# A change to a kernel

A Trainium2 kernel in raw Bass. Each change is traced through the code before it is run; then its result is given, and at the end why.

## The inputs

The reference program's inputs, by name, type and shape:

~~~text
x: float32 [8, 256, 256]
ctx_1024: float32 [8, 77, 256]
mask_Bx1xSxS2_ff1: float32 [8, 1, 256, 77]
g_xattn: float32 [1]
g_ffn: float32 [1]
L0_xattn_wq_w: float32 [256, 256]
L0_xattn_wq_b: float32 [256]
L0_xattn_wk_w: float32 [256, 256]
L0_xattn_wk_b: float32 [256]
L0_xattn_wv_w: float32 [256, 256]
L0_xattn_wv_b: float32 [256]
L0_xattn_wo_w: float32 [256, 256]
L0_xattn_wo_b: float32 [256]
L0_ffn_router_w: float32 [256, 4]
L0_ffn_router_b: float32 [4]
L0_ffn_w1: float32 [4, 256, 1024]
L0_ffn_w3: float32 [4, 256, 1024]
L0_ffn_w2: float32 [4, 1024, 256]
~~~

## The kernel

This version passes the check below. Parts that the changes do not touch are left out, as marked.

~~~python
from contextlib import ExitStack
import numpy as np
import concourse.bass as bass
from concourse import mybir
from concourse.alu_op_type import AluOpType as ALU
ACT = mybir.ActivationFunctionType
F32 = mybir.dt.float32
F32R = mybir.dt.float32r
BF16 = mybir.dt.bfloat16
I32 = mybir.dt.int32
U32 = mybir.dt.uint32
AX = mybir.AxisListType
P = 128
B, SQ, D = 8, 256, 256
SK = 77
H, DH = 16, 16
E, F, TOP = 4, 1024, 2
T = B * SQ
NT = T // P
QT = SQ // P
DC = D // P
HG = H // DC
HR = HG // 2
RT = HR * DH
GK = HG * SK
BK = 4 * SK
NC = -(-GK // P)
# ... lines 28 to 39 stand in the diff
TH = TILE // P
HALF = TILE // 2
FULLS = T * TOP // TILE
HALVES = E - 1
SLOTS = FULLS + HALVES
CAP = T + TILE
GROUPED_ROWS = E * CAP + (E - 1) * TILE
ROW = D + 8
STEPS = T // TILE
# ... lines 49 to 52 left out
RW = 64
FULL = [GB * SQ * TOP * (g + 1) // TILE - E + 1 for g in range(NG - 1)]
TAKEN = [0] + FULL + [FULLS, SLOTS]
EARLY = len(FULL)
# ... lines 57 to 60 left out
TURNS = [(i, c) for i in range(GN) for c in range(DC)]
PIECES = [TURNS[j:j + 3] for j in range(0, len(TURNS), 3)]
# ... lines 63 to 76 stand in the diff
    slot = np.arange(SLOTS)
    two = np.arange(2 * E)
# ... lines 79 to 92 stand in the diff
        def sem(name):
            return keep.enter_context(nc.semaphore(name))
        xall = sb("xall", [P, NT, D])
# ... lines 96 to 107 stand in the diff
        slot_no, slot_row = (line[:, 2 * E * E + STEPS + i * SLOTS:2 * E * E + STEPS + (i + 1) * SLOTS] for i in range(2))
        tail = line[:, 2 * E * E + STEPS + 2 * SLOTS:]
# ... lines 110 to 116 left out
        shared = sb("shared", [P, B * H * VH])
        ctxT = sb("ctxT", [P, DC, B * SK])
        tokens = sb("tokens", [P, NT, 4], I32)
        earlier = sb("earlier", [P, P], BF16)
# ... lines 121 to 141 left out
        one_row = sb("one_row", [P, P])
# ... lines 143 to 160 left out
        owner_no = sb("owner_no", [P, SLOTS])
        start_no = sb("start_no", [P, SLOTS])
        rows_out = shared[:, 0:2 * GN * ROW].rearrange("p (a t n) -> p a t n", a=2, t=GN)
        xn2T = ctxT[:].rearrange("p c n -> p (c n)")[:, 0:DC * GN * P].rearrange("p (j n) -> p j n", n=P)
# ... lines 165 to 177 stand in the diff
        rstd1 = sb("rstd1", [P, NT])
        mean_off = sb("mean_off", [P, NT])
        lowest = sb("lowest", [P, NS, HG])
        rden = sb("rden", [P, HG])
        ctxn = sb("ctxn", [P, 2, QT, H, DH])
        ctxnT = sb("ctxnT", [P, DC, SQ])
        meta = sb("meta", [P, 2, TH, ROW - D])
        att = ExitStack()
        kT = sb("kT", [P, DC, B * SK], stack=att)
# ... lines 187 to 203 stand in the diff
        xt_hi = sb("xt_hi", [P, 2, DC, TILE], F32R)
        xt_lo = sb("xt_lo", [P, 2, DC, TILE], F32R)
        act_g = sb("act_g", [P, 2, TILE])
        w2_hi = sb("w2_hi", [P, 2, 2, D], F32R)
# ... lines 208 to 210 left out
        y_out = sb("y_out", [P, 2, TH, D])
        inner = sb("inner", [P, NB, P])
# ... lines 213 to 242 stand in the diff
        exp_done, turned, turned_copied = sem("exp_done"), sem("turned"), sem("turned_copied")
# ... lines 244 to 249 left out
        route_set, rt_step = sem("route_set"), sem("rt_step")
# ... lines 251 to 255 left out
        def wide(ap, n):
            return ap.unsqueeze(1).to_broadcast([ap.shape[0], n, ap.shape[1]])
# ... lines 258 to 269 left out
        def variance2(dve, k):
# ... lines 271 to 273 left out
            for i in range(GN):
                st = dve.bn_aggr(mv2[:, i], stats2[:, i])
            st.then_inc(aggr2_step, 1)
            dve.wait_ge(aggr2_step, k + 1)
            dve.tensor_scalar(vareps2[:], mv2[:, :, 1], EPS, None, ALU.add).then_inc(stat2_done, 1)
        def deviation2(pool, k):
# ... lines 280 to 282 left out
            pool.tensor_tensor(mean_off2[:], mv2[:, :, 0], rstd2[:], ALU.mult).then_inc(rstd2_step, 1)
            pool.wait_ge(rstd2_step, 2 * k + 2)
            pool.tensor_scalar(mean_off2[:], mean_off2[:], -1.0, 0.0, ALU.mult, ALU.add).then_inc(off2_done, 1)
        def norm2(act, k, some):
            act.wait_ge(off2_done, k + 1)
            if k > 1:
                act.wait_ge(scattered[k % 2], 16 * TOP * GN * (k // 2))
            for i in some:
                act.activation(rows_out[:, k % 2, i, 0:D], token_tile(GN * k + i), ACT.Identity,
                               bias=mean_off2[:, i:i + 1], scale=rstd2[:, i:i + 1]).then_inc(norm2_done, 1)
        def turn2(pe, k, j, bank=ps_route):
# ... lines 294 to 298 left out
            for o, (i, c) in enumerate(PIECES[j]):
                mm = pe.transpose(bank[:, o * P:(o + 1) * P], rows_out[:, k % 2, i, c * P:(c + 1) * P], ident)
# ... lines 301 to 307 left out
        def route_product(pe, k, bank=ps_route, tiles=range(GN)):
            pe.wait_ge(x2T_copied, len(PIECES) * (k + 1))
            for i in tiles:
                for c in range(DC):
                    mm = pe.matmul(bank[:, i * RW:(i + 1) * RW], xn2T[:, DC * i + c], rws[:, c, :],
# ... lines 313 to 365 left out
        def gates(pool, k):
            r = ROUTE * k
            pool.wait_ge(inverted, k + 1)
            pool.tensor_scalar(share[:, :, 0], total[:], tanh_g[:, 1:2], 0.0, ALU.mult, ALU.add).then_inc(rt_step, 1)
            pool.wait_ge(rt_step, r + 14)
            pool.tensor_tensor(share[:, :, 1], share[:, :, 0], behind[:], ALU.mult).then_inc(rt_step, 1)
            pool.wait_ge(rt_step, r + 15)
            pool.tensor_tensor(each[:], pick[:], share[:].unsqueeze(3).to_broadcast([P, GN, TOP, E]), ALU.mult).then_inc(rt_step, 1)
        def fill(pool, k):
            pool.wait_ge(rt_step, ROUTE * k + 16)
            if k > 1:
                pool.wait_ge(scattered[k % 2], 16 * TOP * GN * (k // 2))
            pool.tensor_tensor(rows_out[:, k % 2, :, D:D + E], each[:, :, 0], each[:, :, 1], ALU.add).then_inc(rt_step, 1)
            pool.tensor_copy(rows_out[:, k % 2, :, D + E:].bitcast(I32), tokens[:, GN * k:GN * (k + 1)]).then_inc(rt_step, 1)
        def rank(pe, k):
            pe.wait_ge(rt_step, ROUTE * k + 7)
            pe.wait_ge(lg_copied, k + 1)
# ... lines 383 to 389 stand in the diff
                      start=True, stop=False, skip_group_check=True)
            pe.matmul(ps_route[:, 0:GN * E], earlier[:], picks, start=False, stop=False, skip_group_check=True)
            for j in range(1, GN):
                pe.matmul(ps_route[:, j * E:GN * E], ones[:], picks[:, 0:(GN - j) * E], start=False, stop=False, skip_group_check=True)
            for j in range(GN):
                mm = pe.matmul(ps_route[:, GN * E:(GN + 1) * E], ones[:], picks[:, j * E:(j + 1) * E],
                               start=False, stop=(j == GN - 1), skip_group_check=True)
            mm.then_inc(rank_done, 1)
# ... lines 398 to 597 left out
        def unit_weights(e, f):
            return w13[:, bass.ds(e, 1), :, f * P:(f + 1) * P].rearrange("p o c n -> p (o c) n")
        def pair_w2(e, q):
# ... lines 601 to 606 stand in the diff
                def matrix(w):
                    return w.rearrange("(c p) n -> p c n", p=P)
                def load_x(i):
                    b0, b1 = X_PARTS[i]
                    sp.dma_start(xall[:, b0 * QT:b1 * QT, :], x[b0:b1].rearrange("b (t p) d -> p (b t) d", p=P)).then_inc(ld_x[i], 16)
                sp.dma_start(wks[:], matrix(wk)).then_inc(ld_wk, 16)
                for h in range(2):
                    mine = slice(h * BK, (h + 1) * BK)
                    sp.dma_start(ctxT[:, :, mine], matrix(ctx_t)[:, :, mine]).then_inc(ld_ctx[h], 16)
                load_x(0)
                sp.dma_start(wvs[:], matrix(wv)).then_inc(ld_wv, 16)
                load_x(1)
                sp.dma_start(wqs[:], matrix(wq)).then_inc(ld_wq, 16)
# ... lines 620 to 628 stand in the diff
                    sp.dma_start(w2s[:, e], matrix(w2[e])).then_inc(ld_w2, 16)
                sp.dma_start(grouped.rearrange("(k r) n -> k r n", r=TILE), pad_in.unsqueeze(0).to_broadcast([GROUPED_ROWS // TILE, TILE, ROW])).then_inc(padded, 16)
                sp.dma_start(out[T:T + TILE, :], pad_in[:, 0:D]).then_inc(out_begun, 16)
# ... lines 632 to 638 stand in the diff
                        sp.dma_start(xg[:, s], grouped[bass.ds(r, TILE), 0:D].rearrange("(t p) n -> p t n", p=P)).then_inc(x_in[s], 16)
                    sp.wait_ge(x2_done, b + 1)
                    sp.dma_start(out[b * SQ:(b + 1) * SQ, :].rearrange("(t p) d -> p t d", p=P), xall[:, b * QT:(b + 1) * QT, :]).then_inc(out_begun, 16)
                def load_x(s):
                    sp.wait_ge(x_turned, s - 1)
                    if s in TAKEN:
                        i = TAKEN.index(s)
                        sp.wait_ge(handed, HANDED[i])
# ... lines 647 to 663 left out
            def _(act):
                act.dma_start(small[:], small_in).then_inc(ld_small, 16)
                with nc.allow_non_contiguous_dma(reason="biases laid along the partitions"):
# ... lines 667 to 673 stand in the diff
                    if after_first(b):
                        act.wait_ge(xT_done, b)
                    for t in range(QT):
                        act.activation(xn[:, t], xall[:, bass.ds(b * QT + t, 1), :].rearrange("p o d -> p (o d)"), ACT.Identity,
                                       bias=mean_off[:, bass.ds(b * QT + t, 1)], scale=rstd1[:, bass.ds(b * QT + t, 1)]).then_inc(norm_done, 1)
                norm(0)
                act.wait_ge(ld_columns, 16)
# ... lines 681 to 708 left out
                def body(b, first=False, last=False):
# ... lines 710 to 736 left out
                    else:
                        exponent(b, 2, first)
                        if not first:
# ... lines 740 to 745 stand in the diff
                        probT_copy(b, 2, first)
                    exponent(b + 1, 0, False)
                def ending(b):
# ... lines 749 to 755 left out
                    turned2_copy(act, k, 0, ps_scores[0][:, 0])
# ... lines 757 to 766 stand in the diff
                act.wait_ge(mean_off_done, len(X_PARTS))
                for b in range(2, B - 1):
                    body(b)
                body(B - 1, last=True)
                ending(B - 1)
                def weights_hi(v, e, f):
                    if not (isinstance(v, int) and v < NB):
                        act.wait_ge(up_done, v - NB + 1)
                    act.copy(w_hi[:, f % NB], unit_weights(e, f)).then_inc(w_hi_done, 1)
# ... lines 776 to 794 left out
                def scale(s, a, e):
# ... lines 796 to 809 left out
                def slot(s, a):
                    first, last, n = is_slot(s, 0), is_slot(s, SLOTS - 1), tiles_of(s) * P
# ... lines 812 to 885 left out
                act.activation(column_in[:, 0], half[:, 0:DC], ACT.Silu)
                run_slots(slot, short)
            @block.gpsimd
# ... lines 889 to 900 stand in the diff
                    pool.tensor_tensor(rstd1[:, t0:t1], vareps1[:, t0:t1], half[:, t0:t1], ALU.pow).then_inc(rstd_done, 1)
                def keys(b, g):
                    if after_first(b):
                        pool.wait_ge(scores_done, 2 * (NS * (b - 1) + QT * (g + 1)))
                    pool.tensor_tensor(kblock[:, g], wide(kT[:, g, bass.ds(b * SK, SK)], HR),
                                       head_rows.unsqueeze(2).to_broadcast([P, HR, SK]), ALU.mult).then_inc(kblock_done, 1)
                def bias_add(b):
                    pool.wait_ge(norm_done, 2 * b + 2)
                    pool.tensor_tensor(xall[:, bass.ds(b * QT, QT), :], xall[:, bass.ds(b * QT, QT), :], wide(bos, QT),
                                       ALU.add).then_inc(biased, 1)
# ... lines 911 to 914 left out
                def body(b, first=False, last=False):
# ... lines 916 to 931 left out
                        scatter(pool, FINAL[b - 1], COPIES[4:6])
# ... lines 933 to 938 stand in the diff
                        bias_add(b + 1)
                    if b - 1 in FINAL:
                        scatter(pool, FINAL[b - 1], COPIES[6:8])
                    lower(b, 3)
                    if not last:
                        keys(b + 1, 1)
                    if b in FINAL:
                        if last:
                            scatter(pool, FINAL[b], COPIES[1:8])
                        else:
                            bias_add(b + 1)
                            scatter(pool, FINAL[b], COPIES[0:2])
# ... lines 951 to 973 stand in the diff
                body(B - 1, last=True)
# ... lines 975 to 1019 left out
            def _(dve):
                def sums(i, t0, t1):
                    dve.wait_ge(ld_x[i], 16)
                    for t in range(t0, t1):
                        dve.bn_stats(stats1[:, t], xall[:, t]).then_inc(stat_step, 1)
# ... lines 1025 to 1031 left out
                def off_mean(i):
                    t0, t1 = (QT * b for b in X_PARTS[i])
# ... lines 1034 to 1042 left out
                def mask_scores(b, s, first):
                    n = NS * b + s
                    dve.wait_ge(scores_done, 2 * (n + 1))
                    if not first:
                        dve.wait_ge(exp_done, n + 1 - NS)
                    mask_tile = maskt[:, bass.ds(b * QT + s % QT, 1), :].unsqueeze(2).to_broadcast([P, 2, HG // 2, SK])
                    dve.tensor_tensor(score[:, s].rearrange("p (a h) k -> p a h k", a=2),
                                      ps_scores[s % 2][:, :, 0:BK].rearrange("p a (h k) -> p a h k", k=SK),
                                      mask_tile, ALU.mult).then_inc(masked, 1)
                def sink_zeros(b, s):
                    dve.wait_ge(masked, NS * b + s + 1)
                    dve.scalar_tensor_tensor(out=score[:, s], in0=score[:, s], scalar=0.0, in1=score[:, s],
                                             op0=ALU.is_equal, op1=ALU.add).then_inc(soft_step, 1)
                def find_lowest(b, s):
                    dve.wait_ge(soft_step, NS * b + s + 1)
                    dve.tensor_reduce(lowest[:, s], score[:, s], AX.X, ALU.min).then_inc(lowest_found, 1)
                def divide(b, s, first):
# ... lines 1060 to 1063 left out
                    dve.reciprocal(rden[:], ps_av[:, s // QT, :, DH]).then_inc(rden_done, 1)
                def context(b, s):
# ... lines 1066 to 1070 left out
                    dve.tensor_tensor(ctxn[:, b % 2, t, g * HG:(g + 1) * HG, :], ps_av[:, g, :, 0:DH],
                                      rden[:].unsqueeze(2).to_broadcast([P, HG, DH]), ALU.mult).then_inc(ctx_done, 1)
# ... lines 1073 to 1085 stand in the diff
                        if isinstance(b, int) and b == 1:
                            if s < 2:
                                sums(2, NT - 4 + 2 * s, NT - 2 + 2 * s)
                            elif s == 2:
# ... lines 1090 to 1126 left out
                            lag(dve, FOLLOW[b])
                for i in range(2):
# ... lines 1129 to 1167 stand in the diff
                body(1)
                dve.memset(taken, 0.0).then_inc(route_set, 1)
# ... lines 1170 to 1196 left out
                def slot(s, a):
                    last, n = is_slot(s, SLOTS - 1), tiles_of(s) * P
# ... lines 1199 to 1296 left out
            def _(pe):
                def turn_x(b):
# ... lines 1299 to 1304 stand in the diff
                        for t in range(QT):
                            mm = pe.transpose(ps_misc[:, c * SQ + t * P:c * SQ + (t + 1) * P], xn[:, t, c * P:(c + 1) * P], ident)
                    mm.then_inc(xT_done, 1)
                def project_q(b):
                    pe.wait_ge(xT_copied, b + 1)
                    for g in range(DC):
                        for c in range(DC):
# ... lines 1312 to 1325 stand in the diff
                        pe.wait_ge(q_copied, 2 * b + 2)
                    if t == 0:
                        pe.wait_ge(kblock_done, 2 * b + g + 1)
                    if not (first and s < 2):
                        pe.wait_ge(masked, NS * b + s - 1)
                    for i in range(2):
                        mine = slice(i * RT, (i + 1) * RT)
                        pe.matmul(ps_scores[s % 2][:, i, 0:BK], qT[mine, g, t * P:(t + 1) * P],
                                  kblock[mine, g].rearrange("p h k -> p (h k)"), start=True, stop=True).then_inc(scores_done, 1)
                def turn_p(b, s, first):
# ... lines 1336 to 1339 left out
                    for c in range(NC - 1):
                        mm = pe.transpose(ps_probT[:, c * P:(c + 1) * P], prob[:, s % 2, c * P:(c + 1) * P], ident)
                    mm.then_inc(turned, 1)
                def turn_p_end(b, s, first):
# ... lines 1344 to 1346 left out
                    pe.transpose(ps_probT4[0:ROWS[4], :], prob[:, s % 2, 4 * P:4 * P + ROWS[4]], ident).then_inc(turned, 1)
                def attend(b, s, first):
                    n = NS * b + s
# ... lines 1350 to 1359 stand in the diff
                    pe.wait_ge(ctx_done, NS * (b + 1))
                    if last:
                        pe.wait_ge(x2_done, b)
                    else:
                        pe.wait_ge(q_copied, 2 * (b + 3))
                    for g in range(DC):
                        for t in range(QT):
                            mm = pe.transpose(ps_misc[:, g * SQ + t * P:g * SQ + (t + 1) * P],
                                              ctxn[:, b % 2, t, g * HG:(g + 1) * HG, :].rearrange("p h n -> p (h n)"), ident)
                    mm.then_inc(ctxT_done, 1)
                def project_o(b):
                    pe.wait_ge(ctxT_copied, b + 1)
                    for t in range(QT):
                        for g in range(DC):
# ... lines 1374 to 1379 stand in the diff
                        if b - 1 not in BEGIN:
# ... lines 1381 to 1386 left out
                    if not first and not last:
                        turn_x(b + 1)
                    if not first:
                        attend(b - 1, 3, False)
# ... lines 1391 to 1397 stand in the diff
                    if b not in FOLLOW:
# ... lines 1399 to 1413 left out
                    turn_p_end(b, 1, first)
# ... lines 1415 to 1420 stand in the diff
                        project_o(b - 1)
                    if b in BEGIN and not last:
# ... lines 1423 to 1431 left out
                    if last:
                        pe.wait_ge(masked, NS * B)
                        turn2(pe, BEGIN[b], 0, ps_scores[0][:, 0])
                    attend(b, 2, first)
                    if b in BEGIN and not last:
# ... lines 1437 to 1443 stand in the diff
                        if g == 0:
                            pe.wait_ge(ld_ctx[h], 16)
                        for c in range(DC):
                            mm = pe.matmul(ps_scores[g][:, h, 0:4 * SK], wks[:, c, g * P:(g + 1) * P], ctxT[:, c, h * 4 * SK:(h + 1) * 4 * SK],
                                           start=(c == 0), stop=(c == DC - 1))
# ... lines 1449 to 1487 stand in the diff
                    body(b)
                body(B - 1, last=True)
# ... lines 1490 to 1494 left out
                def turn_in(s, a):
# ... lines 1496 to 1498 left out
                    for c in range(DC):
                        for t in range(tiles_of(s)):
                            mm = pe.transpose(ps_x[:, c, t * P:(t + 1) * P], xg[:, a, t, c * P:(c + 1) * P], ident)
                    mm.then_inc(x_turned, 1)
                def up(u, f, a, n):
# ... lines 1504 to 1507 left out
                    for m in range(2):
                        for c in range(DC):
                            wh, wl = (w[:, f % NB, m * DC + c] for w in (w_hi, w_lo))
                            for lhs, rhs in ((wh, xt_hi), (wh, xt_lo), (wl, xt_hi)):
                                mm = pe.matmul(ps_gu[f % NB][:, m, 0:n], lhs, rhs[:, a, c, 0:n], start=(k == 0), stop=(k % (3 * DC) == 3 * DC - 1),
# ... lines 1513 to 1515 left out
                def down(s, f, a):
# ... lines 1517 to 1523 left out
                    for t in range(tiles_of(s)):
                        hh, hl = (h[:, f % NB, t * P:(t + 1) * P] for h in (hid_hi, hid_lo))
                        wh, wl = (w[:, f // 2 % 2, f % 2] for w in (w2_hi, w2_lo))
                        for i, (lhs, w) in enumerate(((hh, wh), (hh, wl), (hl, wh))):
                            mm = pe.matmul(ps_y[a][:, t], lhs, w, start=(f == 0 and t == 0 and i == 0),
# ... lines 1529 to 1605 left out
def kernel(**inputs):
# ... lines 1607 to 1609 left out
    arrays, args = {}, []
# ... lines 1611 to 1618 stand in the diff
        args.append(nc.dram_tensor(f"in_{name}", a.shape, mybir.dt.from_np(a.dtype), kind="ExternalInput").ap())
    result = nc.dram_tensor("out_x", (T + TILE, D), F32, kind="ExternalOutput").ap()
    grouped = nc.dram_tensor("grouped", (GROUPED_ROWS, ROW), F32, kind="Internal").ap()
# ... lines 1622 to 1624 left out
~~~

## The check

Each version is built for the chip and then run in the instruction-level simulator with its race detector on. The run must end, and the outputs must be finite and agree with the reference within bounds. A version can fail by a data race, a semaphore race, a deadlock, NaN or inf, wrong values, a read of memory that it has not written, or a refusal by the build. The simulator fills memory that was never written with NaN and refuses most reads of bytes that still belong to an earlier tile.

## Change 1, to the kernel above

~~~diff
--- before.py
+++ after.py
@@ -28,12 +28,14 @@
 ROWS = [min(P, GK - c * P) for c in range(NC)]
 HEAD0 = [c * P // SK for c in range(NC)]
 VH = DH + 1
-WIDTH = [((c * P + ROWS[c] - 1) // SK - HEAD0[c] + 1) * VH for c in range(NC)]
-VC = max(WIDTH)
+HEADS = [(c * P + ROWS[c] - 1) // SK - HEAD0[c] + 1 for c in range(NC)]
+HS = max(HEADS)
+STRIPS = [(c, h, max(c * P, h * SK), min(c * P + ROWS[c], (h + 1) * SK)) for c in range(NC) for h in range(HEAD0[c], HEAD0[c] + HEADS[c])]
+BY_ACT = 4
 NS = 2 * QT
 FC = F // P
 X_PARTS = ((0, 1), (1, B // 2), (B // 2, B))
-WARM = 14
+WARM = 12
 UNIT = 2.0 ** -30
 EPS = 1e-5
 TILE = 256
@@ -63,14 +65,8 @@
 NB = 4
 AHEAD = 3
 def constants():
-    row = np.arange(NC * P)
     ident = np.eye(P, dtype=np.float32)
     head_rows = (np.arange(P)[:, None] // DH % HR == np.arange(HR)[None]).astype(np.float32)
-    owner = np.zeros((P, NC, VC), np.float32)
-    for c in range(NC):
-        rows, cols = c * P + np.arange(ROWS[c])[:, None], HEAD0[c] * VH + np.arange(WIDTH[c])[None]
-        owner[:ROWS[c], c, :WIDTH[c]] = rows // SK == cols // VH
-    spread = (row[None] % SK == np.arange(SK)[:, None]).astype(np.float32)
     tie = (np.arange(E)[None, :] < np.arange(E)[:, None]).astype(np.float32).ravel()
     until = (np.arange(E)[None, :] <= np.arange(E)[:, None]).astype(np.float32).ravel()
     earlier = (np.arange(P)[:, None] < np.arange(P)[None, :]).astype(np.float32)
@@ -79,14 +75,13 @@
     until_two = (two[None, :] <= two[:, None]).astype(np.float32).ravel()
     to_next = np.where(two[1:] == E, 1 - E, 1)
     line = np.concatenate([tie, until, TILE * np.arange(STEPS), slot, TILE * slot, np.tile(CAP * np.arange(E), 2), until_two, to_next]).astype(np.float32)
-    small = np.concatenate([ident, earlier, np.repeat(line[None], P, 0)], 1)
-    select = np.concatenate([head_rows, owner.reshape(P, NC * VC), np.pad(spread, ((0, P - SK), (0, 0)))], 1)
+    small = np.concatenate([ident, earlier, head_rows, np.repeat(line[None], P, 0)], 1)
     tokens = np.zeros((P, NT, 4), np.int32)
     tokens[:, :, 0] = np.arange(NT)[None, :] * P + np.arange(P)[:, None]
     pad = np.zeros((TILE, ROW), np.int32)
     pad[:, D + E] = T + np.arange(TILE)
-    return {"small": small, "select": select, "tokens": tokens, "pad": pad.view(np.float32)}
-def flamingo_block(nc, x, ctx_t, mask, rows, columns, wq, wk, wv, wo, rw, w1, w3, w2, small_in, select_in, tokens_in, pad_in, out, grouped):
+    return {"small": small, "tokens": tokens, "pad": pad.view(np.float32)}
+def flamingo_block(nc, x, ctx_t, mask, rows, columns, wq, wk, wv, wo, rw, w1, w3, w2, small_in, tokens_in, pad_in, out, grouped):
     with ExitStack() as keep:
         def sb(name, shape, dt=F32, stack=keep):
             return stack.enter_context(nc.sbuf_tensor(name, shape, dt))
@@ -96,12 +91,12 @@
         w13 = sb("w13", [P, E, 2 * DC, F])
         w2s = sb("w2s", [P, E, FC, D])
         tanh_g = sb("tanh_g", [P, 2])
-        row_in = sb("row_in", [P, 2 * D + E + 2])
-        bvs, bos = row_in[:, 0:D], row_in[:, D:2 * D]
-        rbias, gate_in = row_in[:, 2 * D:2 * D + E], row_in[:, 2 * D + E:]
+        row_in = sb("row_in", [P, D + E + 2])
+        bos = row_in[:, 0:D]
+        rbias, gate_in = row_in[:, D:D + E], row_in[:, D + E:]
         rws = sb("rws", [P, DC, RW])
-        small = sb("small", [P, 2 * P + 6 * E * E + STEPS + 2 * SLOTS + 4 * E - 1])
-        ident, earlier_in, line = small[:, 0:P], small[:, P:2 * P], small[:, 2 * P:]
+        small = sb("small", [P, 2 * P + HR + 6 * E * E + STEPS + 2 * SLOTS + 4 * E - 1])
+        ident, earlier_in, head_rows, line = small[:, 0:P], small[:, P:2 * P], small[:, 2 * P:2 * P + HR], small[:, 2 * P + HR:]
         tie = line[:, 0:E * E].rearrange("p (i j) -> p i j", i=E)
         until = line[:, E * E:2 * E * E].rearrange("p (i j) -> p i j", i=E)
         tile_steps = line[:, 2 * E * E:2 * E * E + STEPS]
@@ -165,13 +160,12 @@
         xg = sb("xg", [P, 2, TH, D])
         ps_route = keep.enter_context(nc.psum_tensor("ps_route", [P, 512], F32))
         ps_probT4 = ps_route[:, 384:512]
-        vals_rows = shared[:].rearrange("p (b n) -> p b n", b=B)
-        vals = shared[0:SK].rearrange("p (b n) -> p b n", b=B)
+        vals = shared[0:SK].rearrange("p (h b g n) -> p h b g n", h=HG, b=B, g=DC)
         wks, wvs = xg[:, 0], xg[:, 1]
         wos = sb("wos", [P, DC, D])
-        column_in = sb("column_in", [P, 2, DC])
-        bqs, bks = column_in[:, 0], column_in[:, 1]
-        blank = one_row
+        column_in = sb("column_in", [P, 3, DC])
+        bqs, bks, bvs = column_in[:, 0], column_in[:, 1], column_in[:, 2]
+        blank = sb("blank", [P, 512], F32R)
         stats1 = sb("stats1", [P, NT, 6])
         mv1 = sb("mv1", [P, NT, 2])
         vareps1 = sb("vareps1", [P, NT])
@@ -187,17 +181,13 @@
         wqs = sb("wqs", [P, DC, D], stack=att)
         xn = sb("xn", [P, QT, D], stack=att)
         xnT = sb("xnT", [P, DC, SQ], stack=att)
-        select = sb("select", [P, HR + NC * VC + NC * P], stack=att)
-        head_rows = select[:, 0:HR]
-        owner = select[:, HR:HR + NC * VC].rearrange("p (c n) -> p c n", c=NC)
-        spread = select[:, HR + NC * VC:]
         qT = sb("qT", [P, DC, SQ], stack=att)
         kblock = sb("kblock", [P, DC, HR, SK], stack=att)
         maskt = sb("maskt", [P, NT, SK], stack=att)
         score = sb("score", [P, NS, HG, SK], stack=att)
         prob = sb("prob", [P, 2, HG * SK], stack=att)
         probT = sb("probT", [P, 2, NC, P], stack=att)
-        vblock = sb("vblock", [P, NC, B, DC, VC], stack=att)
+        vblock = sb("vblock", [P, NC, HS, B, DC, VH], stack=att)
         att.close()
         w_hi = sb("w_hi", [P, NB, 2 * DC, P], F32R)
         w_lo = sb("w_lo", [P, NB, 2 * DC, P], F32R)
@@ -213,30 +203,30 @@
         ps_scores = [keep.enter_context(nc.psum_tensor(f"ps_scores{i}", [P, 2, 512], F32)) for i in range(2)]
         ps_probT, ps_wide, ps_misc = (keep.enter_context(nc.psum_tensor(n, [P, 512], F32)) for n in ("ps_probT", "ps_wide", "ps_misc"))
         ps_av = ps_wide[:, 0:DC * HG * VH].rearrange("p (g h n) -> p g h n", g=DC, h=HG)
-        ps_vals = [(ps_probT, ps_route), (ps_scores[1][:, 0], ps_scores[1][:, 1])]
+        ps_vals = [ps_probT, ps_route, ps_wide, ps_misc]
         def halves(bank):
             return bank.rearrange("p (m n) -> p m n", m=2)
         ps_gu = [halves(bank) for bank in (ps_scores[0][:, 0], ps_scores[0][:, 1], ps_scores[1][:, 0], ps_probT[:])]
         ps_x = halves(ps_scores[1][:, 1])
         ps_y = [halves(bank) for bank in (ps_wide[:], ps_misc[:])]
         ld_x = [sem(f"ld_x{i}") for i in range(len(X_PARTS))]
-        ld_small, ld_select, ld_rows, ld_columns, ld_mask = sem("ld_small"), sem("ld_select"), sem("ld_rows"), sem("ld_columns"), sem("ld_mask")
+        ld_small, ld_rows, ld_columns, ld_mask = sem("ld_small"), sem("ld_rows"), sem("ld_columns"), sem("ld_mask")
         ld_ctx = [sem(f"ld_ctx{i}") for i in range(2)]
         ld_wk, ld_wv, ld_wq, ld_wo, ld_rw = sem("ld_wk"), sem("ld_wv"), sem("ld_wq"), sem("ld_wo"), sem("ld_rw")
         ld_tokens, ld_w13, ld_w2 = sem("ld_tokens"), sem("ld_w13"), sem("ld_w2")
         padded, out_begun = sem("padded"), sem("out_begun")
-        cleared = sem("cleared")
+        cleared, rws_cleared, ones_set, vblock_cleared = sem("cleared"), sem("rws_cleared"), sem("ones_set"), sem("vblock_cleared")
         mean_off_done = sem("mean_off_done")
         mask_ready = sem("mask_ready")
         keys_done, keys_copied = sem("keys_done"), sem("keys_copied")
         vals_done, vals_copied = sem("vals_done"), sem("vals_copied")
-        bo_ready = sem("bo_ready")
+        bo_done, bo_ready = sem("bo_done"), sem("bo_ready")
         tanh_done = sem("tanh_done")
         stat_step, aggr_step, stat_done, rstd_done, norm_done = sem("stat_step"), sem("aggr_step"), sem("stat_done"), sem("rstd_done"), sem("norm_done")
         xT_done, xT_copied = sem("xT_done"), sem("xT_copied")
         q_done, q_copied = sem("q_done"), sem("q_copied")
         kblock_done = sem("kblock_done")
-        vspread_done, vblock_done = sem("vspread_done"), sem("vblock_done")
+        ld_vblock = [sem(f"ld_vblock{i}") for i in range(2)]
         ctxT_done, ctxT_copied = sem("ctxT_done"), sem("ctxT_copied")
         biased = sem("biased")
         scores_done, masked, soft_step, lowest_found, lowered = sem("scores_done"), sem("masked"), sem("soft_step"), sem("lowest_found"), sem("lowered")
@@ -383,7 +373,7 @@
             if k:
                 pe.wait_ge(ranked, k)
             else:
-                pe.wait_ge(route_set, 4)
+                pe.wait_ge(route_set, 3)
                 pe.wait_ge(based, 1)
             picks = chosen_b[:].rearrange("p t e -> p (t e)")
             pe.matmul(ps_route[:, 0:(GN + 1) * E].rearrange("p (t e) -> p t e", e=E), one_row[0:1, :], wide(base[0:1, :], GN + 1),
@@ -601,6 +591,13 @@
             return w2s[:, bass.ds(e, 1), 2 * q:2 * q + 2, :].rearrange("p o f n -> p (o f) n")
         def is_slot(s, n):
             return isinstance(s, int) and s == n
+        def place_values(eng, i, some):
+            eng.wait_ge(vblock_cleared, 1)
+            eng.wait_ge(ones_set, 1)
+            eng.wait_ge(vals_copied, B // 2 * (i + 1))
+            mine = slice(i * B // 2, (i + 1) * B // 2)
+            for c, h, r0, r1 in some:
+                eng.dma_start(vblock[r0 - c * P:r1 - c * P, c, h - HEAD0[c], mine], vals[r0 - h * SK:r1 - h * SK, h, mine]).then_inc(ld_vblock[i], 16)
         with nc.Block() as block:
             @block.sync
             def _(sp):
@@ -620,9 +617,11 @@
                 sp.dma_start(maskt[:], mask.rearrange("b o (t p) k -> p (b o t) k", p=P)).then_inc(ld_mask, 16)
                 load_x(2)
                 sp.dma_start(wos[:], matrix(wo)).then_inc(ld_wo, 16)
-                sp.wait_ge(cleared, 5)
+                sp.wait_ge(rws_cleared, 1)
                 sp.dma_start(rws[:, :, 0:E], matrix(rw)).then_inc(ld_rw, 16)
                 sp.dma_start(tokens[:], tokens_in).then_inc(ld_tokens, 16)
+                place_values(sp, 0, STRIPS[:-BY_ACT])
+                place_values(sp, 1, STRIPS)
                 for e in range(E):
                     for m, w in enumerate((w1, w3)):
                         sp.dma_start(w13[:, e, m * DC:(m + 1) * DC, :], matrix(w[e])).then_inc(ld_w13, 16)
@@ -632,7 +631,7 @@
                 for b in range(B):
                     if b >= B - 2:
                         s = b - (B - 2)
-                        sp.wait_ge(vals_done, 2)
+                        sp.wait_ge(vals_done, 4)
                         sp.wait_ge(handed, HAND * (s + 1))
                         sp.wait_ge(scattered[s], 16 * TOP * GN)
                         r = sp.value_load(slot_start[0:1, s:s + 1], min_val=0, max_val=GROUPED_ROWS - TILE)
@@ -667,7 +666,6 @@
                     act.dma_start(column_in[:].rearrange("p m c -> p (m c)"), columns.rearrange("(m p) -> p m", p=P)).then_inc(ld_columns, 16)
                 act.wait_ge(ld_ctx[1], 16)
                 act.dma_start(row_in[:], rows.unsqueeze(0).to_broadcast([P, rows.shape[0]])).then_inc(ld_rows, 16)
-                act.dma_start(select[:], select_in).then_inc(ld_select, 16)
                 def norm(b):
                     if isinstance(b, int) and b < 2:
                         act.wait_ge(mean_off_done, b + 1)
@@ -740,6 +738,10 @@
                             ctxT_copy(b - 1)
                         probT_copy(b, 1, first)
                         exponent(b, 3, first)
+                        if first:
+                            act.wait_ge(bo_done, 1)
+                            act.wait_ge(tanh_done, 1)
+                            act.activation(bos, ps_misc[:, 0:D], ACT.Copy, scale=tanh_g[:, 0:1]).then_inc(bo_ready, 1)
                         if b in FOLLOW:
                             ranks_copy(act, FOLLOW[b])
                             odds_by_table(act, FOLLOW[b])
@@ -757,10 +759,25 @@
                     norm2(act, k, range(2, GN))
                     probT_copy(b, 3, False)
                     turned2_copy(act, k, 1, ps_scores[0][:, 1])
+                def vals_copy(b):
+                    act.wait_ge(vals_done, b // 2 + 1)
+                    if b == 0:
+                        act.wait_ge(ones_set, 1)
+                    for g in range(DC):
+                        st = act.copy(vals[:, :, b, g, 0:DH],
+                                      ps_vals[b // 2][0:SK, b % 2 * D + g * P:b % 2 * D + (g + 1) * P].rearrange("p (h n) -> p h n", n=DH))
+                    st.then_inc(vals_copied, 1)
                 xT_copy(0)
                 act.wait_ge(ld_rows, 16)
                 act.activation(tanh_g[:], gate_in, ACT.Tanh).then_inc(tanh_done, 1)
+                vals_copy(0)
+                vals_copy(1)
                 q_copy(0)
+                vals_copy(2)
+                vals_copy(3)
+                place_values(act, 0, STRIPS[-BY_ACT:])
+                for b in range(B // 2, B):
+                    vals_copy(b)
                 exponent(0, 0, True)
                 body(0, first=True)
                 body(1)
@@ -889,12 +906,11 @@
             def _(pool):
                 pool.memset(half[:], -0.5).then_inc(cleared, 1)
                 pool.memset(euler[:], float(np.e))
-                pool.memset(blank[:], 0.0).then_inc(cleared, 1)
-                pool.wait_ge(cleared, 2)
-                pool.memset(shared[P // 2:], 0.0).then_inc(cleared, 1)
-                pool.wait_ge(cleared, 3)
-                pool.memset(vals.rearrange("p b (h n) -> p b h n", n=VH)[:, :, :, DH:], 1.0).then_inc(cleared, 1)
-                pool.memset(rws[:], 0.0).then_inc(cleared, 1)
+                pool.memset(blank[:].bitcast(F32), 0.0).then_inc(cleared, 1)
+                pool.memset(vals[:, :, :, :, DH:], 1.0).then_inc(ones_set, 1)
+                pool.memset(rws[:], 0.0).then_inc(rws_cleared, 1)
+                pool.memset(vblock[:], 0.0).then_inc(vblock_cleared, 1)
+                pool.memset(one_row[:], 1.0).then_inc(cleared, 1)
                 def rsqrt(i):
                     t0, t1 = (QT * b for b in X_PARTS[i])
                     pool.wait_ge(stat_done, i + 1)
@@ -933,6 +949,9 @@
                     lower(b, 2)
                     if b == 1:
                         rsqrt(2)
+                    if first:
+                        pool.wait_ge(bo_ready, 1)
+                        bias_add(b)
                     if b in FINAL and not last:
                         keys(b + 1, 0)
                     elif not last:
@@ -951,23 +970,17 @@
                 pool.wait_ge(cleared, 1)
                 rsqrt(0)
                 rsqrt(1)
-                pool.wait_ge(ld_select, 16)
+                pool.wait_ge(ld_small, 16)
                 pool.wait_ge(keys_copied, 1)
                 keys(0, 0)
                 pool.wait_ge(ld_mask, 16)
                 pool.tensor_scalar(maskt[:], maskt[:], -UNIT / np.sqrt(DH), 0.0, ALU.mult, ALU.add).then_inc(mask_ready, 1)
                 pool.wait_ge(keys_copied, 2)
                 keys(0, 1)
-                pool.wait_ge(tanh_done, 1)
-                pool.wait_ge(ld_rows, 16)
-                pool.tensor_scalar(bos, bos, tanh_g[:, 0:1], 0.0, ALU.mult, ALU.add).then_inc(bo_ready, 1)
-                pool.wait_ge(bo_ready, 1)
-                bias_add(0)
                 body(0, first=True)
                 body(1)
                 pool.wait_ge(ld_tokens, 16)
                 pool.memset(ones[:], 1.0).then_inc(route_set, 1)
-                pool.memset(one_row[:], 1.0).then_inc(route_set, 1)
                 pool.tensor_copy(earlier[:], earlier_in).then_inc(route_set, 1)
                 for b in range(2, B - 1):
                     body(b)
@@ -1073,13 +1086,6 @@
                 def finish(b, s, first):
                     divide(b, s, first)
                     context(b, s)
-                def values(c, i):
-                    dve.wait_ge(vspread_done, 2 * c + i + 1)
-                    n = WIDTH[c]
-                    half_b = slice(i * B // 2, (i + 1) * B // 2)
-                    dve.tensor_tensor(vblock[0:ROWS[c], c, half_b, :, 0:n].rearrange("p b g n -> p (b g) n"),
-                                      ps_vals[0][i][0:ROWS[c], 0:B * n].rearrange("p (a n) -> p a n", n=n),
-                                      wide(owner[0:ROWS[c], c, 0:n], B), ALU.mult).then_inc(vblock_done, 1)
                 def body(b):
                     for s in range(NS):
                         mask_scores(b, s, False)
@@ -1129,39 +1135,12 @@
                     sums(i, *(QT * b for b in X_PARTS[i]))
                     variance_of_x(i)
                     off_mean(i)
-                dve.wait_ge(cleared, 4)
-                dve.wait_ge(ld_rows, 16)
-                for i in range(2):
-                    if i:
-                        dve.wait_ge(mask_ready, 1)
-                        mask_scores(0, 0, True)
-                        sink_zeros(0, 0)
-                        find_lowest(0, 0)
-                    dve.wait_ge(vals_done, i + 1)
-                    for j in range(4):
-                        dve.tensor_tensor(vals[:, 4 * i + j, :].rearrange("p (h n) -> p h n", n=VH)[:, :, 0:DH],
-                                          ps_vals[i][j // 2][0:SK, (j % 2) * D:(j % 2 + 1) * D].rearrange("p (h n) -> p h n", n=DH),
-                                          bvs[0:SK, :].rearrange("p (h n) -> p h n", n=DH), ALU.add).then_inc(vals_copied, 1)
-                dve.wait_ge(ld_select, 16)
-                values(0, 0)
-                values(0, 1)
-                mask_scores(0, 1, True)
-                values(1, 0)
-                sink_zeros(0, 1)
-                values(1, 1)
-                find_lowest(0, 1)
-                values(2, 0)
-                values(2, 1)
-                mask_scores(0, 2, True)
-                values(3, 0)
-                values(3, 1)
-                values(NC - 1, 0)
-                values(NC - 1, 1)
-                for s in range(2, NS):
-                    if s > 2:
-                        mask_scores(0, s, True)
-                    t0 = NT - 8 + 2 * (s - 2)
-                    sums(2, t0, t0 + 2)
+                dve.wait_ge(mask_ready, 1)
+                for s in range(NS):
+                    mask_scores(0, s, True)
+                    if s > 1:
+                        t0 = NT - 8 + 2 * (s - 2)
+                        sums(2, t0, t0 + 2)
                     sink_zeros(0, s)
                     find_lowest(0, s)
                 finish(0, 0, True)
@@ -1299,6 +1278,10 @@
                     pe.wait_ge(norm_done, 2 * b + 2)
                     if after_first(b):
                         pe.wait_ge(q_copied, 2 * b)
+                    if b == 1:
+                        pe.wait_ge(vals_copied, B)
+                    if b == 2:
+                        pe.wait_ge(bo_ready, 1)
                     if not (isinstance(b, int) and b <= 2):
                         pe.wait_ge(x2_done, b - 2)
                     for c in range(DC):
@@ -1312,14 +1295,6 @@
                             mm = pe.matmul(ps_misc[:, g * SQ:(g + 1) * SQ], wqs[:, c, g * P:(g + 1) * P], xnT[:, c, :],
                                            start=(c == 0), stop=(c == DC - 1))
                     mm.then_inc(q_done, 1)
-                def spread_v(c, i):
-                    if c:
-                        pe.wait_ge(vblock_done, 2 * (c - 1) + i + 1)
-                    n = WIDTH[c]
-                    pe.matmul(ps_vals[0][i][0:ROWS[c], 0:B * n].rearrange("p (b g n) -> p b g n", g=DC, n=n),
-                              spread[:, c * P:c * P + ROWS[c]],
-                              vals_rows[:, i * B // 2:(i + 1) * B // 2, :].rearrange("p b (g n) -> p b g n", g=DC)[:, :, :, HEAD0[c] * VH:HEAD0[c] * VH + n],
-                              start=True, stop=True).then_inc(vspread_done, 1)
                 def scores(b, s, first):
                     g, t = s // QT, s % QT
                     if s == 0:
@@ -1350,10 +1325,11 @@
                     pe.wait_ge(turned_copied, 2 * (n + 1))
                     if not (first and s == 0):
                         pe.wait_ge(ctx_done, n)
+                    if s == 0 and b % (B // 2) == 0:
+                        pe.wait_ge(ld_vblock[b // (B // 2)], 16 * len(STRIPS))
                     for c in range(NC):
-                        w = WIDTH[c]
-                        mm = pe.matmul(ps_av[:].rearrange("p g h n -> p g (h n)")[:, :, HEAD0[c] * VH:HEAD0[c] * VH + w], probT[0:ROWS[c], s % 2, c, :],
-                                       vblock[0:ROWS[c], c, bass.ds(b, 1), :, 0:w].rearrange("p o g n -> p (o g) n"),
+                        mm = pe.matmul(ps_av[:, :, HEAD0[c]:HEAD0[c] + HEADS[c], :], probT[0:ROWS[c], s % 2, c, :],
+                                       vblock[0:ROWS[c], c, 0:HEADS[c], b].rearrange("p s g n -> p g s n"),
                                        start=(c == 0), stop=(c == NC - 1), skip_group_check=True)
                     mm.then_inc(av_done, 1)
                 def turn_ctx(b, last):
@@ -1374,6 +1350,13 @@
                             mm = pe.matmul(ps_misc[:, t * D:(t + 1) * D], ctxnT[:, g, t * P:(t + 1) * P], wos[:, g, :],
                                            start=(g == 0), stop=(g == DC - 1))
                     mm.then_inc(wo_done, 1)
+                def project_bias():
+                    pe.wait_ge(q_copied, 4)
+                    pe.wait_ge(ld_columns, 16)
+                    pe.wait_ge(ld_rows, 16)
+                    for g in range(DC):
+                        pe.matmul(ps_misc[:, 0:D], bvs[:, g:g + 1].to_broadcast([P, P]), wos[:, g, :], start=(g == 0), stop=False)
+                    pe.matmul(ps_misc[:, 0:D], one_row[0:1, :], bos[0:1, :], start=False, stop=True).then_inc(bo_done, 1)
                 def body(b, first=False, last=False):
                     if not first:
                         turn_p(b - 1, 3, False)
@@ -1391,7 +1374,7 @@
                     if b in FOLLOW:
                         route_product(pe, FOLLOW[b])
                     if first:
-                        pe.wait_ge(vblock_done, 2 * NC)
+                        pe.wait_ge(vals_copied, B)
                         pe.wait_ge(ld_wo, 16)
                         pe.wait_ge(ld_rw, 16)
                     turn_p(b, 0, first)
@@ -1415,6 +1398,8 @@
                     if not last:
                         scores(b + 1, 0, False)
                     attend(b, 1, first)
+                    if first:
+                        project_bias()
                     if b in FOLLOW:
                         rank(pe, FOLLOW[b])
                     if not first:
@@ -1437,7 +1422,7 @@
                         turn2(pe, BEGIN[b], 2)
                 pe.wait_ge(cleared, 2)
                 for i in range(WARM):
-                    pe.matmul(ps_misc[:, 0:P], blank[:], blank[:], start=True, stop=True)
+                    pe.matmul(ps_misc[:], blank[:, 0:P], blank[:], start=True, stop=True)
                 pe.wait_ge(ld_wk, 16)
                 for g in range(DC):
                     for h in range(2):
@@ -1449,39 +1434,27 @@
                     mm.then_inc(keys_done, 1)
                 pe.wait_ge(ld_small, 16)
                 turn_x(0)
-                def values(i, some):
-                    for j in some:
+                def values(i):
+                    for j in range(2):
                         for c in range(DC):
-                            mm = pe.matmul(ps_vals[i][j // 2][0:SK, (j % 2) * D:(j % 2 + 1) * D],
-                                           ctxT[:, c, (4 * i + j) * SK:(4 * i + j + 1) * SK],
+                            mm = pe.matmul(ps_vals[i][0:SK, j * D:(j + 1) * D], ctxT[:, c, (2 * i + j) * SK:(2 * i + j + 1) * SK],
                                            wvs[:, c, :], start=(c == 0), stop=(c == DC - 1))
-                    if some[-1] == 3:
-                        mm.then_inc(vals_done, 1)
+                    mm.then_inc(vals_done, 1)
                 pe.wait_ge(ld_wv, 16)
-                values(0, range(0, 2))
+                values(0)
                 pe.wait_ge(ld_wq, 16)
                 project_q(0)
-                values(0, range(2, 4))
+                values(1)
                 scores(0, 0, True)
                 pe.wait_ge(keys_copied, 2)
-                values(1, range(0, 4))
-                pe.wait_ge(vals_copied, B)
-                pe.wait_ge(ld_select, 16)
-                spread_v(0, 0)
-                spread_v(0, 1)
                 scores(0, 1, True)
-                spread_v(1, 0)
-                spread_v(1, 1)
+                values(2)
+                pe.wait_ge(q_copied, 2)
+                values(3)
                 scores(0, 2, True)
-                spread_v(2, 0)
                 turn_x(1)
-                spread_v(2, 1)
                 scores(0, 3, True)
-                spread_v(3, 0)
-                spread_v(3, 1)
                 project_q(1)
-                spread_v(4, 0)
-                spread_v(4, 1)
                 body(0, first=True)
                 body(1)
                 for b in range(2, B - 1):
@@ -1611,8 +1584,8 @@
     laid = {"x": inputs["x"],
             "ctx_t": np.asarray(inputs["ctx_1024"]).transpose(2, 0, 1).reshape(D, B * SK),
             "mask": inputs["mask_Bx1xSxS2_ff1"],
-            "rows": np.concatenate([inputs[n] for n in ("L0_xattn_wv_b", "L0_xattn_wo_b", "L0_ffn_router_b", "g_xattn", "g_ffn")]),
-            "columns": np.concatenate([inputs[n] for n in ("L0_xattn_wq_b", "L0_xattn_wk_b")])}
+            "rows": np.concatenate([inputs[n] for n in ("L0_xattn_wo_b", "L0_ffn_router_b", "g_xattn", "g_ffn")]),
+            "columns": np.concatenate([inputs[n] for n in ("L0_xattn_wq_b", "L0_xattn_wk_b", "L0_xattn_wv_b")])}
     for name, a in list(laid.items()) + [(n, inputs[n]) for n in _WEIGHTS] + list(constants().items()):
         a = np.ascontiguousarray(a)
         arrays[f"in_{name}"] = a
~~~

### Trace

1. Inventory, in the diff's order.
 - Constants: `HEADS`, `HS`, `STRIPS`, `BY_ACT` replace the widths; `WARM` is 12; `owner` and `spread` go; `head_rows` moves into `small`.
 - Buffers: `row_in` loses D columns; `vals` becomes an (h b g n) view of `shared`; `column_in` gains `bvs`; `blank` is its own F32R tensor; `select` goes; `vblock` is reshaped.
 - PSUM: `ps_vals` is now ps_probT, ps_route, ps_wide, ps_misc.
 - Semaphores: new `rws_cleared`, `ones_set`, `vblock_cleared`, `bo_done`, `ld_vblock[2]`; gone are `ld_select`, `vspread_done`, `vblock_done`. The first rank waits for `route_set` 3.
 - SP and Act: `place_values` DMAs fill `vblock`; the xg load waits for `vals_done` 4; Act gets `vals_copy` and the scaled bias copy.
 - Pool: new memsets, and `bias_add(0)` moves into body(0).
 - DVE: the value work goes.
 - PE: new waits in `turn_x`, `attend` reads the new `vblock`, `project_bias` is new, and the spreads go.

2. Shapes. HG=8, SK=77, GK=616, NC=5, ROWS=128,128,128,128,104. HEAD0 is 0,1,3,4,6 and HEADS is 2,3,2,3,2, so HS=3 and there are 12 strips. First strip: (0,0,0,77), rows 0:77 from `vals` 0:77. Second: (0,1,77,128), `vblock` rows 77:128 from `vals` rows 0:51. Last: (4,7,539,616), rows 27:104 of chunk 4, slot 1, from rows 0:77. All are in bounds. `vals` needs 8*8*2*17=2176 columns, which is the width of `shared`. `vblock` holds 5*3*8*2*17=4080 elements, against 5*8*2*51=4080 before. Slots outside a strip stay at the memset's zero.

3. Space. Persistent growth is 2048+16+8-1024=1048 bytes, and the attention stack loses 899*4=3596. The total cannot be formed from the printed lines, and the growth is small. The expert buffers now overlay different attention buffers: `w_lo` reaches kblock and maskt. Act writes `w_hi` after `ending`, past the last exponent and so past the scores and masks, but the writers of `w_lo` and `w2_hi` are left out. Nothing is decided there.

4. Do the PSUM banks collide?
 - `values(0)` and `values(1)` use ps_probT and ps_route. Body(0) waits `vals_copied, B` before `turn_p`.
 - `values(2)` uses ps_wide, which `attend(0,0)` overwrites after the same wait.
 - `values(3)` uses ps_misc after `pe.wait_ge(q_copied, 2)`; then `turn_x(1)` waits `vals_copied, B`.
 No bank is overwritten before its copy.

5. Is there a startup cycle? Act runs vals_copy(0), (1), q_copy(0), (2), (3), its four DMAs, then (4) to (7). PE runs values(0), project_q(0), values(1), scores(0,0), scores(0,1), values(2), values(3), scores(0,2). Copies 0 and 1 need `vals_done` 1, copies 2 and 3 need 2, copies 4 and 5 need 3, and copies 6 and 7 need 4. scores(0,0) needs q_copy(0), which needs nothing later. scores(0,2) needs `masked` 1, which needs `mask_ready` and scores(0,0). DVE no longer waits on values. No cycle shows.

6. Is the value bias correct? `vals` omits bv. The context is divided by the ones-column sum, so the missing term is bv through wo. `project_bias` forms the sum over g of bvs[:,g] times wos[:,g], adds one_row times bos, and Act scales by tanh_g[:,0:1]. `columns` has m = 3*DC, matching `[P, 3, DC]`. PE waits for `ld_columns`, `ld_rows` and `ld_wo`. The memset of one_row precedes keys(0,0) on Pool, whose `kblock_done` PE has waited for. ps_misc is free by `q_copied, 4`, and `turn_x(2)` waits `bo_ready`. Act overwrites bos only after `bo_done`, and Pool reads it after `bo_ready`. The values hold.

7. Counts. `cleared` reaches 2 at blank, so the warmup reads written zeros. `route_set` lost its one_row increment, so 4 becomes 3. `ld_vblock[0]` receives 8 DMAs from SP and 4 from Act, `ld_vblock[1]` 12 from SP; both are awaited in full at 16*12=192. Whether the builder accepts an F32 memset under an F32R matmul operand is not something the Trainium skill says.

8. How long are the strip DMAs allowed to read `vals`? They read `shared`, which `rows_out = shared[:, 0:2 * GN * ROW]` reuses. GN is in lines left out but is pinned by printed ones. `turn2(..., 2)` needs three pieces, so 2*GN>=7. 2*GN*264<=2176 gives GN<=4. Hence GN=4 and a group is two batches.

9. Half 0: `attend(0,0)` waits `ld_vblock[0]` at 192 before any context exists, and norm2(0) depends on x2 of batches 0 and 1 through `off2_done`. Those reads are ordered before any write of rows_out.

10. Half 1: its wait is `if s == 0 and b % (B // 2) == 0`, which with B=8 fires for `ld_vblock[1]` only at b=4. norm2(act,0) writes `rows_out[:, 0, i, 0:D]` after `off2_done` 1, with no scatter wait since k is 0. Its columns lie in 0..1055, and a `vals` head takes 8*2*17=272 columns, so heads 0 to 2 of all eight batches, and most of head 3, are under them. Partitions 0 to 76 are shared. The half-1 DMA of h=0 reads columns 136:272, inside tile 0 (0:256).

11. Does another chain reach the half-1 completions before norm2(0)? Its inputs are batches 0 and 1, whose attends waited only `ld_vblock[0]`. `ld_vblock` is a new name, and its only wait is in `attend`. If norm2(0) were held until after attend(4,0) by stream position, this would close. The BEGIN table is not printed, but the body code starts a group in one body and follows in the next. Body(7) begins a group (`BEGIN[b]` when last), and one more is handled in the tail. Four groups of two then place the starts at bodies 3, 5 and 7, so norm2(0) falls in body 3, before attend(4,0).

12. Does SP's issue order help? The later DMAs for w13, w2 and padded are on the same queue, but the Trainium skill's DMA page says completion there is not FIFO per issuing engine and only the full 16 means all data landed. The write side of rows_out waits on none of these before norm2(0). The old PE reads of `vals` were ordered through `vspread_done`; that protection left with them. `fill` on Pool writes columns D to ROW of the same region, also with no scatter wait at k=0.

13. Weighing. Shapes, bias algebra, counts and PSUM reuse hold. The finding is the unordered pair of half-1 strip reads of `shared` and the norm2(0) writes. In time the reads likely finish early, so values would be right, but nothing orders them and the race detector is on. Lesser risks are the F32R memset and the shifted overlays. The forecast is a data race on `shared`.

Verdict before the run: it fails with a data race (chance of passing: 17 in 100).

### Result

The version deadlocked.

~~~text
DeadlockException: Deadlock detected!
simulate(): machine quiescent with 5 timeline(s) still parked — deadlock:
  Core 0: ACT waits for PL, PL waits for ACT.
  The program has branches, so an instruction said to be still to come may never run.
  Core 0: ACT is stuck at I-814 (EventSemaphore, just before kernel.py:695): lowered (Sem151) is 3 and must be >= 4. PL I-4089 (TensorTensor, kernel.py:929) would add 1, but comes 3 instructions after I-4084, where PL is stuck; 28 more instructions would add to it.
  Core 0: PL is stuck at I-4084 (EventSemaphore, just before kernel.py:925): bo_ready (Sem130) is 0 and must be >= 1. ACT I-818 (Activation, kernel.py:744) would add 1, but comes 3 instructions after I-814, where ACT is stuck.
  Core 0: SP is stuck at I-106 (DMACopy, kernel.py:640): x2_done (Sem159) is 0 and must be >= 1. DVE I-4762 (TensorScalarPtr, kernel.py:1053) would add 1, but comes 38 instructions after I-4703, where DVE is stuck; 7 more instructions would add to it.
  Core 0: PE is stuck at I-7792 (EventSemaphore, just before kernel.py:1331): turned_copied (Sem154) is 4 and must be >= 6. ACT I-821 (TensorCopy, kernel.py:701) would add 1, but comes 5 instructions after I-814, where ACT is stuck; 59 more instructions would add to it.
  Core 0: DVE is stuck at I-4703 (EventSemaphore, just before kernel.py:1077): av_done (Sem155) is 2 and must be >= 3. PE I-7797 (Matmult, kernel.py:1331) would add 1, but comes 5 instructions after I-7792, where PE is stuck; 29 more instructions would add to it.
~~~

## Trying a fix

Act is parked in `exponent(0, 3)` with `lowered` at 3 of 4. Pool is parked in the new `bias_add(0)` with `bo_ready` at 0; its fourth `lowered` increment, in `lower(0, 3)`, stands behind that wait. The change put the only `bo_ready` increment behind `exponent(b, 3, first)`, closing a cycle. PE's `turned_copied` wait for 6 is `attend(0, 2)`, so it has already issued `project_bias`: `bo_done` needs nothing from `exponent(0, 3)`. The scaled copy can therefore precede that exponent. Moving Pool's wait instead would also move `bias_add(1)`, which reads `bos`. The run stopped before the separate race of steps 8 to 12 could show: only `attend(4, 0)` waits for `ld_vblock[1]`, and `norm2(act, 0)` likely runs in body 3, so that write gets a wait too.

~~~diff
--- before.py
+++ after.py
@@ -278,4 +278,6 @@
             if k > 1:
                 act.wait_ge(scattered[k % 2], 16 * TOP * GN * (k // 2))
+            if k == 0:
+                act.wait_ge(ld_vblock[1], 16 * len(STRIPS))
             for i in some:
                 act.activation(rows_out[:, k % 2, i, 0:D], token_tile(GN * k + i), ACT.Identity,
@@ -738,9 +740,9 @@
                             ctxT_copy(b - 1)
                         probT_copy(b, 1, first)
-                        exponent(b, 3, first)
                         if first:
                             act.wait_ge(bo_done, 1)
                             act.wait_ge(tanh_done, 1)
                             act.activation(bos, ps_misc[:, 0:D], ACT.Copy, scale=tanh_g[:, 0:1]).then_inc(bo_ready, 1)
+                        exponent(b, 3, first)
                         if b in FOLLOW:
                             ranks_copy(act, FOLLOW[b])
~~~

Act can now scale `bos` once `project_bias` ends, so Pool adds the bias to batches 0 and 1, reaches `lower(0, 3)` and frees `exponent(0, 3)`. The wait for 192 on `ld_vblock[1]` needs only copies made before body(0), so it should close no new cycle, and it orders all half-1 reads before `rows_out`. No space or count changes. The remaining risk is a fault in left-out lines after body(0), which the deadlock kept from running. Chance of passing: 77 in 100.

The patched version passed the check.

The run confirms that the copy of `bos` before `exponent(b, 3, first)` cures the cycle; the patched version was not run on a chip. Besides the copies named above, the 192 on `ld_vblock[1]` also needs `vblock_cleared` and `ones_set`, which Pool sets before its own body(0). No run tested the `norm2` wait alone, and body 3 is a guess at the unprinted BEGIN table. That `bias_add(1)` stands before `lower(0, 3)` also rests on an unprinted table, FINAL. `fill` at k=0 has no such wait of its own; its order after `norm2` runs through left-out lines.

## Why change 1 failed

A wait blocks every later instruction on its engine, so two engines stop for good when each one's needed increment lies behind the other's wait. The message lists exactly that: each needed increment comes 3 instructions after the instruction where the other engine is stuck. Before the change Pool set `bo_ready` itself ahead of body(0), with `tanh_done` and `ld_rows` as that step's own waits; neither comes from Act's body, so Act's place in the body did not matter. A chip would hang too (not run), since neither wait can be met in any timing.

The trace in hindsight. Step 6 went wrong. It closed `bo_ready` with "Act overwrites bos only after `bo_done`, and Pool reads it after `bo_ready`", which checks the data order but not what each engine must pass first. Step 5 looked for a cycle only at startup and stopped before body(0). The printed lines `exponent(b, 3, first)` followed by the bias copy on Act, against `pool.wait_ge(bo_ready, 1)` before `lower(b, 3)` on Pool, pointed to it; the wait on `lowered` inside `exponent` and its increment inside `lower` stand in left-out lines and are known here from the message.

The race of steps 8 to 12 was never reached in the failing run. The patched version makes `norm2` at k=0 wait for `ld_vblock[1]`, but no run had the cycle cured without that wait, so the race in the failing version remains likely, not run. Step 11 guessed the group starts at bodies 3, 5 and 7 from an unprinted table. The missing wait stands without that guess, but the order it claims does not. Step 10 also puts columns 136:272 inside 0:256; they only overlap it, in 136:256, which is enough for its point.

To carry over. When a change adds a wait between engines, as where a value that an engine computed for itself is moved to another engine, list everything that must run before the increment, on its own engine and through that engine's waits on others, and check that none of it is queued behind the new wait, inside loop bodies as well as at startup.
